# A change to a kernel

A Trainium2 kernel in raw Bass. Each change is traced through the code before it is run; then its result is given, and at the end why.

## The inputs

From the reference program:

~~~python
kernel_name = 'mk_macaron_d1_jaxref_r8_6b26a0'
_drawn_inputs = setup_inputs
def setup_inputs(seed: int=0):
    np.random.seed(seed)
    _w = jnp.asarray
    def _L0_attn_setup():
        import jax, jax.numpy as jnp
        import numpy as np
        HEADS = 8
        BLOCK = 32
        key = jax.random.key(seed)
        ks = jax.random.split(key, 4)
        b, n, d, f = (4, 512, 128, 128)
        x = jax.random.normal(ks[0], (b, n, d), dtype=jnp.float32)
        w_qkv = jax.random.normal(ks[1], (3 * d, d), dtype=jnp.float32) * d ** (-0.5)
        w_out = jax.random.normal(ks[2], (d, d), dtype=jnp.float32) * d ** (-0.5)
        b_out = jnp.zeros((d,), dtype=jnp.float32)
        proj = jax.random.normal(ks[3], (HEADS, d // HEADS, f), dtype=jnp.float32) * (d // HEADS) ** (-0.5)
        return {'x': x, 'w_qkv': w_qkv, 'w_out': w_out, 'b_out': b_out, 'proj': proj}
    _L0_attn_in = _L0_attn_setup()
    def _L0_ffn_setup():
        import jax, jax.numpy as jnp
        import numpy as np
        HIDDEN = 128
        INTER = 512
        key = jax.random.key(seed)
        k1, k2, k3, k4, k5 = jax.random.split(key, 5)
        hidden_states = jax.random.normal(k1, (4, 256, HIDDEN), dtype=jnp.float32)
        W1 = jax.random.normal(k2, (HIDDEN, INTER), dtype=jnp.float32) * (1.0 / np.sqrt(HIDDEN))
        b1 = jax.random.normal(k3, (INTER,), dtype=jnp.float32) * 0.02
        W2 = jax.random.normal(k4, (INTER, HIDDEN), dtype=jnp.float32) * (1.0 / np.sqrt(INTER))
        b2 = jax.random.normal(k5, (HIDDEN,), dtype=jnp.float32) * 0.02
        return {'hidden_states': hidden_states, 'W1': W1, 'b1': b1, 'W2': W2, 'b2': b2}
    _L0_ffn_in = _L0_ffn_setup()
    _d = {'L0_attn_x': _L0_attn_in['x'], 'L0_attn_w_qkv': _L0_attn_in['w_qkv'], 'L0_attn_w_out': _L0_attn_in['w_out'], 'L0_attn_b_out': _L0_attn_in['b_out'], 'L0_attn_proj': _L0_attn_in['proj'], 'L0_ffn_W1': _L0_ffn_in['W1'], 'L0_ffn_b1': _L0_ffn_in['b1'], 'L0_ffn_W2': _L0_ffn_in['W2'], 'L0_ffn_b2': _L0_ffn_in['b2']}
    _x0 = _d['L0_attn_x']
    _d['L0_attn_x'] = jax.random.normal(jax.random.fold_in(jax.random.key(seed), 1), (4, 512, 128), dtype=_x0.dtype)
    del _x0
    return _d
def setup_inputs(seed=0):
    import zlib
    import numpy as np
    out = dict(_drawn_inputs(seed))
    spreads = {'L0_attn_b_out': (0.0, 0.1)}
    factors = {'L0_attn_proj': 4.806, 'L0_ffn_b1': 5.173, 'L0_ffn_b2': 3.11}
    for name, (base, spread) in spreads.items():
        noise = np.random.default_rng([zlib.crc32(name.encode()), seed]).standard_normal(out[name].shape)
        drawn = base * np.exp(spread * noise) if base else spread * noise
        out[name] = jnp.asarray(drawn.astype(out[name].dtype))
    for name, factor in factors.items():
        out[name] = (out[name] * factor).astype(out[name].dtype)
    return out
~~~

## The kernel

This version passes the check below.

~~~python
from contextlib import ExitStack
import concourse.bass as bass
from concourse import mybir
F32 = mybir.dt.float32
F32R = mybir.dt.float32r
ALU = mybir.AluOpType
ACT = mybir.ActivationFunctionType
P = 128
D = 128
INTER = 512
NI = INTER // P
HEADS = 8
HD = D // HEADS
F = 128
BLOCK = 32
CHUNK = 512
NT = CHUNK // P
NB = P // BLOCK
VW = HD + 1
ROWS = 4 * HD
HALF = HEADS // 2
GROUP = 2
NG = HEADS // GROUP
FEAT_BUFS = 3
EPS = 1e-5
Z_EPS = 1e-8
def macaron_kernel(nc, x, w_qkv, w_out, b_out, proj, W1, b1, W2, b2, out):
    B, N, _ = x.shape
    NC = B * N // CHUNK
    x_chunks = x.rearrange("b n d -> (b n) d").rearrange("(c t p) d -> c p t d", p=P, t=NT)
    out_chunks = out.rearrange("b n d -> (b n) d").rearrange("(c t p) d -> c p t d", p=P, t=NT)
    with ExitStack() as ctx:
        def sb(name, shape, dt=F32):
            return ctx.enter_context(nc.sbuf_tensor(name, shape, dt))
        def sem(name):
            return ctx.enter_context(nc.semaphore(name))
        w1 = sb("w1", [P, INTER])
        w1_hi = sb("w1_hi", [P, INTER], F32R)
        w1_lo = sb("w1_lo", [P, INTER], F32R)
        w2 = sb("w2", [P, NI, D])
        wqkv_rows = sb("wqkv_rows", [P, 3, D])
        wqk_hi = sb("wqk_hi", [P, 2, D], F32R)
        wqk_lo = sb("wqk_lo", [P, 2, D], F32R)
        wv_hi = sb("wv_hi", [P, D], F32R)
        wv_lo = sb("wv_lo", [P, D], F32R)
        wout_rows = sb("wout_rows", [P, D])
        woutT = sb("woutT", [P, D])
        proj_rows = sb("proj_rows", [ROWS, HEADS, F])
        proj_round = sb("proj_round", [ROWS, HEADS, F], F32R)
        proj_packed = sb("proj_packed", [ROWS + 1, HEADS, F], F32R)
        bias_rows = sb("bias_rows", [NI + 1, D])
        bias_cols = sb("bias_cols", [P, NI + 1])
        bout_bc = sb("bout_bc", [P, D])
        ident = sb("ident", [P, P])
        minus_half = sb("minus_half", [P, NC * NT])
        minus_one = sb("minus_one", [P, 1])
        x_in = sb("x_in", [P, NC, NT, D])
        x1 = sb("x1", [P, NT, D])
        x1_bout = sb("x1_bout", [P, NT, D])
        x2 = sb("x2", [P, NT, D])
        x2_kept = sb("x2_kept", [P, NT, D])
        x3 = sb("x3", [P, NT, D])
        tiles = [NC * NT, NT, NT]
        stats = [sb(f"stats{k}", [P, tiles[k], 6]) for k in range(3)]
        gap = [sb(f"gap{k}", [P, tiles[k]]) for k in range(3)]
        gap_sq = [sb(f"gap_sq{k}", [P, tiles[k]]) for k in range(3)]
        both = [sb(f"both{k}", [P, tiles[k], 2]) for k in range(3)]
        spread = [sb(f"spread{k}", [P, tiles[k]]) for k in range(3)]
        mean = [sb(f"mean{k}", [P, tiles[k]]) for k in range(3)]
        var_eps = [sb(f"var_eps{k}", [P, tiles[k]]) for k in range(3)]
        rstd = [sb(f"rstd{k}", [P, tiles[k]]) for k in range(3)]
        xn = [sb(f"xn{k}", [P, tiles[k], D]) for k in range(3)]
        xnT_hi = [sb(f"xnT_hi{k}", [P, tiles[k] * P], F32R) for k in range(3)]
        xnT_lo = [sb(f"xnT_lo{k}", [P, tiles[k] * P], F32R) for k in range(3)]
        hidden = [sb(f"hidden{k}", [P, NI, CHUNK]) for k in range(2)]
        yT = [sb(f"yT{k}", [P, CHUNK]) for k in range(2)]
        qk_hi = sb("qk_hi", [P, 2, CHUNK], F32R)
        qk_lo = sb("qk_lo", [P, 2, CHUNK], F32R)
        qk_packed = sb("qk_packed", [ROWS + 1, HEADS, 2, CHUNK], F32R)
        expo = sb("expo", [P, 2, 2, CHUNK])
        feat = sb("feat", [P, FEAT_BUFS, 2, CHUNK])
        scores_sb = sb("scores_sb", [P, 2, GROUP, NT, BLOCK])
        v_blocks = sb("v_blocks", [P, NT, HEADS, NB, VW])
        z = sb("z", [P, 2, HALF, NB])
        z_inv = sb("z_inv", [P, 2, HALF, NB])
        attn = sb("attn", [P, NB, HEADS, HD])
        attnT = sb("attnT", [P, NT, NB, BLOCK])
        wide = [ctx.enter_context(nc.psum_tensor(f"wide{i}", [P, 2, CHUNK], F32)) for i in range(2)]
        S = ctx.enter_context(nc.psum_tensor("S", [P, CHUNK], F32))[:, :]
        O = ctx.enter_context(nc.psum_tensor("O", [P, CHUNK], F32))[:, :]
        X = [ctx.enter_context(nc.psum_tensor(f"X{i}", [P, CHUNK], F32))[:, :] for i in range(2)]
        w_loaded = [sem(f"w_loaded{i}") for i in range(7)]
        x_first = sem("x_first")
        x_rest = sem("x_rest")
        qk_moved = [sem(f"qk_moved{g}") for g in range(2)]
        stored = sem("stored")
        pool_set = sem("pool_set")
        w_act = sem("w_act")
        consts = sem("consts")
        w_turned = sem("w_turned")
        w_split = sem("w_split")
        turned = [sem(f"turned{k}") for k in range(3)]
        hidden_sum = [sem(f"hidden_sum{k}") for k in range(2)]
        y_sum = [sem(f"y_sum{k}") for k in range(2)]
        y_turned = [sem(f"y_turned{k}") for k in range(2)]
        qk_sum = sem("qk_sum")
        v_sum = sem("v_sum")
        t_sum = sem("t_sum")
        scored = sem("scored")
        mixed = sem("mixed")
        attn_turned = sem("attn_turned")
        out_sum = sem("out_sum")
        exp_done = sem("exp_done")
        scores_out = sem("scores_out")
        xn_hi = [sem(f"xn_hi{k}") for k in range(3)]
        hidden_ready = [sem(f"hidden_ready{k}") for k in range(2)]
        y_ready = [sem(f"y_ready{k}") for k in range(2)]
        q_hi_ready = sem("q_hi_ready")
        v_ready = sem("v_ready")
        attnT_ready = sem("attnT_ready")
        stat_part = [sem(f"stat_part{k}") for k in range(3)]
        xn_ready = [sem(f"xn_ready{k}") for k in range(3)]
        xn_lo = [sem(f"xn_lo{k}") for k in range(3)]
        feat_ready = sem("feat_ready")
        z_part = sem("z_part")
        attn_ready = sem("attn_ready")
        x1_ready = sem("x1_ready")
        x2_ready = sem("x2_ready")
        x3_ready = sem("x3_ready")
        k_hi_ready = sem("k_hi_ready")
        qk_lo_ready = sem("qk_lo_ready")
        rstd_ready = [sem(f"rstd_ready{k}") for k in range(3)]
        x1_bout_ready = sem("x1_bout_ready")
        x2_kept_ready = sem("x2_kept_ready")
        W_W1, W_QKV, W_BIAS, W_W2, W_PROJ, W_OUT, W_BOUT = range(7)
        def wait(eng, semaphore, count):
            if not isinstance(count, int) or count > 0:
                eng.wait_ge(semaphore, count)
        block = ctx.enter_context(nc.Block())
        def schedule(eng, step):
            step(0, ahead=True, ffn_b=False)
            with eng.Fori(1, NC - 1) as c:
                step(c, ahead=True, ffn_b=True)
            step(NC - 1, ahead=False, ffn_b=True)
        @block.sync
        def _(sp):
            def move_qk(c):
                def spread_rows(source, g, first):
                    heads = slice(g * HALF, (g + 1) * HALF)
                    for r in (first, first + 2 * HD):
                        sp.dma_start(qk_packed[r:r + HD, heads, :, :].bitcast(F32),
                                     source[g * HALF * HD:(g + 1) * HALF * HD, :, :].bitcast(F32)
                                     ).then_inc(qk_moved[g], 16)
                wait(sp, q_hi_ready, c + 1)
                wait(sp, k_hi_ready, c + 1)
                spread_rows(qk_hi, 0, 0)
                wait(sp, qk_lo_ready, 2 * c + 2)
                spread_rows(qk_lo, 0, HD)
                spread_rows(qk_hi, 1, 0)
                spread_rows(qk_lo, 1, HD)
            def store(c):
                wait(sp, x3_ready, c + 1)
                sp.dma_start(out_chunks[c], x3[:, :, :]).then_inc(stored, 16)
            def step(c, ahead, ffn_b):
                if ahead:
                    move_qk(c + 1)
                if ffn_b:
                    store(c - 1)
            sp.dma_start(x_in[:, 0, :, :], x_chunks[0]).then_inc(x_first, 16)
            sp.dma_start(w1[:, :], W1).then_inc(w_loaded[W_W1], 16)
            sp.dma_start(wqkv_rows[:, :, :], w_qkv.rearrange("(s r) d -> r s d", s=3)).then_inc(w_loaded[W_QKV], 16)
            sp.dma_start(w2[:, :, :], W2.rearrange("(i p) d -> p i d", p=P)).then_inc(w_loaded[W_W2], 16)
            for c in range(1, NC):
                sp.dma_start(x_in[:, c, :, :], x_chunks[c]).then_inc(x_rest, 16)
            move_qk(0)
            schedule(sp, step)
            store(NC - 1)
            sp.wait_ge(stored, 16 * NC)
        @block.tensor
        def _(pe):
            def turn_normed(k, c, bank):
                first = NT * c if k == 0 else 0
                for t in range(NT):
                    wait(pe, xn_ready[k], NT * c + t + 1)
                    mm = pe.transpose(bank[:, t * P:(t + 1) * P], xn[k][:, first + t, :], ident[:, :])
                mm.then_inc(turned[k], 1)
            def split_product(bank, w_hi, w_lo, k, tokens=slice(0, CHUNK)):
                pe.matmul(bank, w_hi, xnT_hi[k][:, tokens], start=True, stop=False)
                pe.matmul(bank, w_lo, xnT_hi[k][:, tokens], start=False, stop=False)
                return pe.matmul(bank, w_hi, xnT_lo[k][:, tokens], start=False, stop=True)
            def ffn_up(k, c, i, bank):
                cols = slice(i * P, (i + 1) * P)
                tokens = bass.ds(c * CHUNK, CHUNK) if k == 0 else slice(0, CHUNK)
                split_product(bank, w1_hi[:, cols], w1_lo[:, cols], 2 * k, tokens).then_inc(hidden_sum[k], 1)
            def ffn_down(k, c, i, bank):
                wait(pe, hidden_ready[k], NI * c + i + 1)
                mm = pe.matmul(bank, w2[:, i, :], hidden[k][:, i, :], start=(i == 0), stop=(i == NI - 1))
                if i == NI - 1:
                    mm.then_inc(y_sum[k], 1)
            def turn_y(k, c, bank):
                wait(pe, y_ready[k], c + 1)
                for t in range(NT):
                    mm = pe.transpose(bank[:, t * P:(t + 1) * P], yT[k][:, t * P:(t + 1) * P], ident[:, :])
                mm.then_inc(y_turned[k], 1)
            def qk_product(c):
                wait(pe, xn_hi[1], c + 1)
                wait(pe, xn_lo[1], c + 1)
                for s in range(2):
                    split_product(wide[0][:, s, :], wqk_hi[:, s, :], wqk_lo[:, s, :], 1).then_inc(qk_sum, 1)
            def v_product(c):
                for t in range(NT):
                    bank, tokens = wide[1][:, 0, t * D:(t + 1) * D], slice(t * P, (t + 1) * P)
                    pe.matmul(bank, xnT_hi[1][:, tokens], wv_hi[:, :], start=True, stop=False)
                    pe.matmul(bank, xnT_hi[1][:, tokens], wv_lo[:, :], start=False, stop=False)
                    mm = pe.matmul(bank, xnT_lo[1][:, tokens], wv_hi[:, :], start=False, stop=True)
                mm.then_inc(v_sum, 1)
            def feature_product(c, h):
                for s in range(2):
                    mm = pe.matmul(wide[h % 2][:, s, :], proj_packed[:, h, :], qk_packed[:, h, s, :],
                                   start=True, stop=True)
                mm.then_inc(t_sum, 1)
            def score(c, h):
                g = h // GROUP
                wait(pe, feat_ready, HEADS * c + h + 1)
                if h and h % GROUP == 0:
                    wait(pe, scores_out, NG * c + h // GROUP)
                for t in range(NT):
                    for j in range(NB):
                        tok = slice(t * P + j * BLOCK, t * P + (j + 1) * BLOCK)
                        col = ((h % GROUP) * NT + t) * BLOCK
                        mm = pe.matmul(S[j * BLOCK:(j + 1) * BLOCK, col:col + BLOCK],
                                       feat[:, h % FEAT_BUFS, 1, tok], feat[:, h % FEAT_BUFS, 0, tok],
                                       start=True, stop=True)
                mm.then_inc(scored, 1)
            def mix(c, g):
                wait(pe, scores_out, NG * c + g + 1)
                for hh in range(GROUP):
                    h = g * GROUP + hh
                    col = (h % (HALF)) * NB * VW
                    for t in range(NT):
                        mm = pe.matmul(O[t * BLOCK:(t + 1) * BLOCK, col:col + NB * VW],
                                       scores_sb[:, g % 2, hh, t, :],
                                       v_blocks[:, t, h, :, :].rearrange("p j w -> p (j w)"),
                                       start=True, stop=True)
                mm.then_inc(mixed, 1)
            def turn_attn(c, bank):
                wait(pe, attn_ready, 2 * c + 2)
                for j in range(NB):
                    mm = pe.transpose(bank[:, j * P:(j + 1) * P],
                                      attn[:, j, :, :].rearrange("p h d -> p (h d)"), ident[:, :])
                mm.then_inc(attn_turned, 1)
            def out_product(c, bank):
                wait(pe, attnT_ready, c + 1)
                for t in range(NT):
                    mm = pe.matmul(bank[:, t * D:(t + 1) * D],
                                   attnT[:, t, :, :].rearrange("p j q -> p (j q)"), woutT[:, :],
                                   start=True, stop=True)
                mm.then_inc(out_sum, 1)
            def step(c, ahead, ffn_b):
                wait(pe, qk_moved[0], 4 * 16 * (c + 1))
                feature_product(c, 0)
                wait(pe, v_ready, NB * (c + 1))
                feature_product(c, 1)
                if ffn_b:
                    turn_normed(2, c - 1, O)
                if ahead:
                    wait(pe, xn_lo[0], NC)
                    ffn_up(0, c + 1, 0, X[0])
                    ffn_up(0, c + 1, 1, X[1])
                    wait(pe, hidden_ready[0], NI * (c + 1) + 1)
                    ffn_up(0, c + 1, 2, X[0])
                wait(pe, feat_ready, HEADS * c + 1)
                feature_product(c, 2)
                score(c, 0)
                if ahead:
                    wait(pe, hidden_ready[0], NI * (c + 1) + 2)
                    ffn_up(0, c + 1, 3, X[1])
                wait(pe, feat_ready, HEADS * c + 2)
                feature_product(c, 3)
                score(c, 1)
                if ahead:
                    wait(pe, hidden_ready[0], NI * (c + 1) + 3)
                    ffn_down(0, c + 1, 0, X[0])
                    ffn_down(0, c + 1, 1, X[0])
                wait(pe, feat_ready, HEADS * c + 3)
                wait(pe, qk_moved[1], 4 * 16 * (c + 1))
                feature_product(c, 4)
                score(c, 2)
                if ffn_b:
                    wait(pe, xn_lo[2], c)
                mix(c, 0)
                if ahead:
                    ffn_down(0, c + 1, 2, X[0])
                    ffn_down(0, c + 1, 3, X[0])
                wait(pe, feat_ready, HEADS * c + 4)
                feature_product(c, 5)
                score(c, 3)
                if ahead:
                    turn_y(0, c + 1, X[1])
                wait(pe, feat_ready, HEADS * c + 5)
                feature_product(c, 6)
                score(c, 4)
                mix(c, 1)
                if ffn_b:
                    ffn_up(1, c - 1, 0, X[0])
                wait(pe, feat_ready, HEADS * c + 6)
                feature_product(c, 7)
                score(c, 5)
                if ffn_b:
                    if ahead:
                        wait(pe, x1_ready, c + 2)
                    ffn_up(1, c - 1, 1, X[1])
                score(c, 6)
                if ffn_b:
                    wait(pe, hidden_ready[1], NI * (c - 1) + 1)
                    ffn_up(1, c - 1, 2, X[0])
                    wait(pe, hidden_ready[1], NI * (c - 1) + 2)
                if ahead:
                    if not ffn_b:
                        wait(pe, x1_ready, c + 2)
                    turn_normed(1, c + 1, X[1])
                wait(pe, attn_ready, 2 * c + 1)
                mix(c, 2)
                score(c, 7)
                mix(c, 3)
                if ahead:
                    wait(pe, feat_ready, HEADS * c + 7)
                    qk_product(c + 1)
                if ffn_b:
                    wait(pe, hidden_ready[1], NI * (c - 1) + 3)
                    ffn_up(1, c - 1, 3, X[0])
                turn_attn(c, X[1])
                if ffn_b:
                    wait(pe, hidden_ready[1], NI * c)
                    ffn_down(1, c - 1, 0, X[0])
                out_product(c, O)
                if ffn_b:
                    ffn_down(1, c - 1, 1, X[0])
                if ahead:
                    wait(pe, feat_ready, HEADS * c + 8)
                    v_product(c + 1)
                if ffn_b:
                    ffn_down(1, c - 1, 2, X[0])
                    ffn_down(1, c - 1, 3, X[0])
                    turn_y(1, c - 1, S)
            pe.wait_ge(consts, 1)
            pe.wait_ge(w_loaded[W_BIAS], 32)
            pe.transpose(S[:, 0:NI + 1], bias_rows[:, :], ident[0:NI + 1, 0:NI + 1]).then_inc(w_turned, 1)
            turn_normed(0, 0, X[1])
            pe.wait_ge(w_loaded[W_QKV], 16)
            for s in range(3):
                pe.transpose(wide[1][:, 0, s * D:(s + 1) * D], wqkv_rows[:, s, :], ident[:, :])
            pe.wait_ge(w_loaded[W_OUT], 16)
            pe.transpose(wide[1][:, 0, 3 * D:4 * D], wout_rows[:, :], ident[:, :]).then_inc(w_turned, 1)
            pe.wait_ge(w_split, 2)
            pe.wait_ge(w_loaded[W_W2], 16)
            wait(pe, xn_lo[0], 1)
            for i in range(NI):
                if i >= 2:
                    wait(pe, hidden_ready[0], i - 1)
                ffn_up(0, 0, i, X[i % 2])
            for c in range(1, NC):
                turn_normed(0, c, wide[0][:, c % 2, :] if c < 3 else O)
            wait(pe, hidden_ready[0], 3)
            for i in range(NI):
                ffn_down(0, 0, i, X[0])
            turn_y(0, 0, X[1])
            wait(pe, x1_ready, 1)
            turn_normed(1, 0, X[1])
            pe.wait_ge(w_split, 9)
            pe.wait_ge(xn_lo[0], NC)
            qk_product(0)
            v_product(0)
            pe.wait_ge(w_split, 12)
            pe.wait_ge(consts, 7)
            schedule(pe, step)
            turn_normed(2, NC - 1, O)
            pe.wait_ge(xn_lo[2], NC)
            ffn_up(1, NC - 1, 0, wide[0][:, 0, :])
            ffn_up(1, NC - 1, 1, wide[0][:, 1, :])
            ffn_up(1, NC - 1, 2, wide[1][:, 0, :])
            ffn_up(1, NC - 1, 3, wide[1][:, 1, :])
            for i in range(NI):
                ffn_down(1, NC - 1, i, X[0])
            turn_y(1, NC - 1, X[1])
        @block.scalar
        def _(act):
            def normed_hi(k, c, bank):
                wait(act, turned[k], c + 1)
                tokens = slice(c * CHUNK, (c + 1) * CHUNK) if k == 0 else slice(0, CHUNK)
                nc.scalar.copy(xnT_hi[k][:, tokens], bank).then_inc(xn_hi[k], 1)
            def relu(k, c, i, bank):
                wait(act, hidden_sum[k], NI * c + i + 1)
                nc.scalar.activation(hidden[k][:, i, :], bank, ACT.Relu,
                                     bias=bias_cols[:, i:i + 1]).then_inc(hidden_ready[k], 1)
            def y_out(k, c, bank):
                wait(act, y_sum[k], c + 1)
                nc.scalar.activation(yT[k][:, :], bank, ACT.Identity, bias=bias_cols[:, NI:NI + 1],
                                     scale=0.5).then_inc(y_ready[k], 1)
            def exp(c, h):
                wait(act, t_sum, HEADS * c + h + 1)
                wait(act, feat_ready, HEADS * c + h - 1)
                nc.scalar.activation(expo[:, h % 2, :, :], wide[h % 2][:, :, :], ACT.Exp,
                                     bias=minus_one[:, 0:1]).then_inc(exp_done, 1)
            def scores_copy(c, g):
                wait(act, scored, HEADS * c + GROUP * (g + 1))
                wait(act, mixed, NG * c + g - 1)
                nc.scalar.copy(scores_sb[:, g % 2, :, :, :].rearrange("p h t q -> p (h t q)"),
                               S[:, 0:GROUP * NT * BLOCK]).then_inc(scores_out, 1)
            def q_hi_copy(c):
                wait(act, qk_sum, 2 * c + 1)
                for g in range(2):
                    wait(act, qk_moved[g], 4 * 16 * c)
                nc.scalar.copy(qk_hi[:, 0, :], wide[0][:, 0, :]).then_inc(q_hi_ready, 1)
            def v_copy(c):
                wait(act, v_sum, c + 1)
                wait(act, mixed, NG * c)
                for j in range(NB):
                    rows = slice(j * BLOCK, (j + 1) * BLOCK)
                    nc.scalar.copy(v_blocks[rows, :, :, j, 0:HD].rearrange("p t h d -> p (t h) d"),
                                   wide[1][rows, 0, :].rearrange("p (th d) -> p th d", d=HD)).then_inc(v_ready, 1)
            def attn_copy(c):
                wait(act, attn_turned, c + 1)
                wait(act, out_sum, c)
                nc.scalar.copy(attnT[:, :, :, :].rearrange("p t j q -> p j t q"),
                               X[1].rearrange("p (j t q) -> p j t q", j=NB, t=NT)).then_inc(attnT_ready, 1)
            def step(c, ahead, ffn_b):
                exp(c, 0)
                exp(c, 1)
                if ffn_b:
                    normed_hi(2, c - 1, O)
                if ahead:
                    relu(0, c + 1, 0, X[0])
                    relu(0, c + 1, 1, X[1])
                exp(c, 2)
                if ahead:
                    relu(0, c + 1, 2, X[0])
                exp(c, 3)
                if ahead:
                    relu(0, c + 1, 3, X[1])
                scores_copy(c, 0)
                exp(c, 4)
                if ahead:
                    y_out(0, c + 1, X[0])
                exp(c, 5)
                scores_copy(c, 1)
                exp(c, 6)
                if ffn_b:
                    relu(1, c - 1, 0, X[0])
                exp(c, 7)
                scores_copy(c, 2)
                if ffn_b:
                    relu(1, c - 1, 1, X[1])
                    relu(1, c - 1, 2, X[0])
                if ahead:
                    normed_hi(1, c + 1, X[1])
                scores_copy(c, 3)
                if ahead:
                    q_hi_copy(c + 1)
                if ffn_b:
                    relu(1, c - 1, 3, X[0])
                attn_copy(c)
                if ahead:
                    v_copy(c + 1)
                if ffn_b:
                    y_out(1, c - 1, X[0])
            act.dma_start(bias_rows[0:NI, :], b1.rearrange("(i p) -> i p", p=P)).then_inc(w_loaded[W_BIAS], 16)
            act.dma_start(bias_rows[NI:NI + 1, :], b2.rearrange("(a d) -> a d", a=1)).then_inc(w_loaded[W_BIAS], 16)
            act.dma_start(wout_rows[:, :], w_out).then_inc(w_loaded[W_OUT], 16)
            for r in range(0, ROWS, HD):
                act.dma_start(proj_rows[r:r + HD, :, :], proj.rearrange("h d f -> d h f")).then_inc(w_loaded[W_PROJ], 16)
            act.dma_start(bout_bc[:, :], b_out.rearrange("(a d) -> a d", a=1).broadcast_to([P, D])).then_inc(w_loaded[W_BOUT], 16)
            act.wait_ge(w_turned, 1)
            nc.scalar.copy(bias_cols[:, 0:NI], S[:, 0:NI])
            nc.scalar.mul(bias_cols[:, NI:NI + 1], S[:, NI:NI + 1], 0.5).then_inc(w_act, 1)
            normed_hi(0, 0, X[1])
            act.wait_ge(w_act, 1)
            for i in range(NI):
                relu(0, 0, i, X[i % 2])
            for c in range(1, NC):
                normed_hi(0, c, wide[0][:, c % 2, :] if c < 3 else O)
            y_out(0, 0, X[0])
            normed_hi(1, 0, X[1])
            q_hi_copy(0)
            act.wait_ge(consts, 7)
            v_copy(0)
            schedule(act, step)
            normed_hi(2, NC - 1, O)
            for i in range(NI):
                relu(1, NC - 1, i, wide[i // 2][:, i % 2, :])
            y_out(1, NC - 1, X[0])
        @block.vector
        def _(dve):
            def norm_stats(k, n, src, tiles=slice(0, NT)):
                base = 4 * n
                for t in range(tiles.stop - tiles.start):
                    bn = nc.vector.bn_stats(stats[k][:, tiles.start + t, :], src[:, t, :])
                bn.then_inc(stat_part[k], 1)
                even, odd = stats[k][:, tiles, 0:3], stats[k][:, tiles, 3:6]
                wait(dve, stat_part[k], base + 1)
                nc.vector.tensor_tensor(gap[k][:, tiles], even[:, :, 1], odd[:, :, 1], ALU.subtract)
                nc.vector.tensor_tensor(both[k][:, tiles, :], even[:, :, 1:3], odd[:, :, 1:3], ALU.add).then_inc(stat_part[k], 1)
                wait(dve, stat_part[k], base + 2)
                nc.vector.tensor_tensor(gap_sq[k][:, tiles], gap[k][:, tiles], gap[k][:, tiles], ALU.mult)
                nc.vector.tensor_scalar(mean[k][:, tiles], both[k][:, tiles, 0], 0.5, None, ALU.mult)
                nc.vector.tensor_scalar(spread[k][:, tiles], both[k][:, tiles, 1], 1.0 / D, EPS, ALU.mult, ALU.add).then_inc(stat_part[k], 1)
                wait(dve, stat_part[k], base + 3)
                nc.vector.scalar_tensor_tensor(out=var_eps[k][:, tiles], in0=gap_sq[k][:, tiles], scalar=0.25,
                                               in1=spread[k][:, tiles], op0=ALU.mult, op1=ALU.add).then_inc(stat_part[k], 1)
            def norm_apply(k, n, src, tiles=slice(0, NT)):
                wait(dve, rstd_ready[k], n + 1)
                for t in range(tiles.start, tiles.stop):
                    nc.vector.tensor_scalar(xn[k][:, t, :], src[:, t - tiles.start, :], mean[k][:, t:t + 1],
                                            rstd[k][:, t:t + 1], ALU.subtract, ALU.mult).then_inc(xn_ready[k], 1)
            def normed_lo(k, c, bank):
                tokens = slice(c * CHUNK, (c + 1) * CHUNK) if k == 0 else slice(0, CHUNK)
                wait(dve, xn_hi[k], c + 1)
                nc.vector.tensor_tensor(xnT_lo[k][:, tokens], bank, xnT_hi[k][:, tokens].bitcast(F32),
                                        ALU.subtract).then_inc(xn_lo[k], 1)
            def feature(c, h):
                wait(dve, exp_done, HEADS * c + h + 1)
                wait(dve, scored, HEADS * c + h + 1 - FEAT_BUFS if h >= FEAT_BUFS else HEADS * c)
                nc.vector.scalar_tensor_tensor(
                    out=feat[:, h % FEAT_BUFS, :, :], in0=expo[:, h % 2, :, :], scalar=1.0,
                    in1=wide[h % 2][:, :, :], op0=ALU.min, op1=ALU.max).then_inc(feat_ready, 1)
            def divide(c, half):
                n = HALF
                sums = O[:, 0:n * NB * VW].rearrange("p (h j w) -> p h j w", h=n, j=NB)
                wait(dve, mixed, NG * c + 2 * (half + 1))
                nc.vector.tensor_scalar(z[:, half, :, :], sums[:, :, :, HD], Z_EPS, None,
                                        ALU.add).then_inc(z_part, 1)
                wait(dve, z_part, 4 * c + 2 * half + 1)
                nc.vector.reciprocal(z_inv[:, half, :, :], z[:, half, :, :]).then_inc(z_part, 1)
                wait(dve, z_part, 4 * c + 2 * half + 2)
                wait(dve, attn_turned, c)
                nc.vector.tensor_tensor(
                    attn[:, :, n * half:n * (half + 1), :].rearrange("p j h d -> p h j d"),
                    sums[:, :, :, 0:HD],
                    z_inv[:, half, :, :].rearrange("p h (j a) -> p h j a", a=1).broadcast_to([P, n, NB, HD]),
                    ALU.mult).then_inc(attn_ready, 1)
            def step(c, ahead, ffn_b):
                if ffn_b:
                    norm_apply(2, c - 1, x2)
                feature(c, 0)
                feature(c, 1)
                if ffn_b:
                    normed_lo(2, c - 1, O)
                for h in range(2, 5):
                    feature(c, h)
                if ahead:
                    ffn_a_residual(c + 1)
                feature(c, 5)
                if ahead:
                    norm_stats(1, c + 1, x1)
                feature(c, 6)
                divide(c, 0)
                if ahead:
                    norm_apply(1, c + 1, x1)
                feature(c, 7)
                if ahead:
                    normed_lo(1, c + 1, X[1])
                divide(c, 1)
                if ahead:
                    qk_parts(c + 1)
                wait(dve, out_sum, c + 1)
                wait(dve, x1_bout_ready, c + 1)
                if ffn_b:
                    wait(dve, x2_kept_ready, c)
                add_residual(x2, x1_bout, O, x2_ready)
                wait(dve, x2_ready, c + 1)
                norm_stats(2, c, x2)
                if ffn_b:
                    wait(dve, y_turned[1], c)
                    if not ahead:
                        wait(dve, stored, 16 * (c - 1))
                    add_residual(x3, x2_kept, S, x3_ready)
            def ffn_a_residual(c):
                wait(dve, y_turned[0], c + 1)
                wait(dve, x1_bout_ready, c)
                add_residual(x1, x_in[:, c, :, :], X[1], x1_ready)
                wait(dve, x1_ready, c + 1)
            def add_residual(dst, src, bank, ready):
                nc.vector.tensor_tensor(dst[:, :, :], src[:, :, :], bank.rearrange("p (t d) -> p t d", d=D),
                                        ALU.add).then_inc(ready, 1)
            def qk_parts(c):
                wait(dve, qk_sum, 2 * c + 2)
                for g in range(2):
                    wait(dve, qk_moved[g], 4 * 16 * c)
                nc.vector.tensor_copy(qk_hi[:, 1, :], wide[0][:, 1, :]).then_inc(k_hi_ready, 1)
                for s, ready in ((0, q_hi_ready), (1, k_hi_ready)):
                    wait(dve, ready, c + 1)
                    nc.vector.tensor_tensor(qk_lo[:, s, :], wide[0][:, s, :], qk_hi[:, s, :].bitcast(F32),
                                            ALU.subtract).then_inc(qk_lo_ready, 1)
            dve.wait_ge(x_first, 16)
            norm_stats(0, 0, x_in[:, 0, :, :])
            dve.wait_ge(w_loaded[W_W1], 16)
            nc.vector.tensor_copy(w1_hi[:, :], w1[:, :]).then_inc(w_split, 1)
            dve.wait_ge(w_split, 1)
            nc.vector.tensor_tensor(w1_lo[:, :], w1[:, :], w1_hi[:, :].bitcast(F32), ALU.subtract).then_inc(w_split, 1)
            norm_apply(0, 0, x_in[:, 0, :, :])
            normed_lo(0, 0, X[1])
            dve.wait_ge(w_turned, 2)
            turned_w = wide[1][:, 0, :].rearrange("p (s c) -> p s c", c=D)
            for s in range(2):
                nc.vector.tensor_copy(wqk_hi[:, s, :].rearrange("p (g d h) -> p g d h", g=2, h=HALF),
                                      turned_w[:, s, :].rearrange("p (g h d) -> p g d h", g=2, h=HALF)).then_inc(w_split, 1)
            nc.vector.tensor_copy(wv_hi[:, :], turned_w[:, 2, :]).then_inc(w_split, 1)
            dve.wait_ge(w_split, 5)
            for s in range(2):
                nc.vector.tensor_tensor(wqk_lo[:, s, :].rearrange("p (g d h) -> p g d h", g=2, h=HALF),
                                        turned_w[:, s, :].rearrange("p (g h d) -> p g d h", g=2, h=HALF),
                                        wqk_hi[:, s, :].rearrange("p (g d h) -> p g d h", g=2, h=HALF).bitcast(F32),
                                        ALU.subtract).then_inc(w_split, 1)
            nc.vector.tensor_tensor(wv_lo[:, :], turned_w[:, 2, :], wv_hi[:, :].bitcast(F32),
                                    ALU.subtract).then_inc(w_split, 1)
            nc.vector.tensor_copy(woutT[:, :], turned_w[:, 3, :]).then_inc(w_split, 1)
            dve.wait_ge(w_loaded[W_PROJ], 16 * 4)
            nc.vector.tensor_copy(proj_round[:, :, :], proj_rows[:, :, :]).then_inc(w_split, 1)
            nc.vector.tensor_copy(proj_packed[0:2 * HD, :, :], proj_rows[0:2 * HD, :, :]).then_inc(w_split, 1)
            dve.wait_ge(w_split, 10)
            nc.vector.tensor_tensor(proj_packed[2 * HD:ROWS, :, :], proj_rows[2 * HD:ROWS, :, :],
                                    proj_round[2 * HD:ROWS, :, :].bitcast(F32), ALU.subtract).then_inc(w_split, 1)
            dve.wait_ge(x_rest, 16 * (NC - 1))
            others = slice(NT, NC * NT)
            norm_stats(0, 1, x_in[:, 1:, :, :].rearrange("p c t d -> p (c t) d"), others)
            norm_apply(0, 1, x_in[:, 1:, :, :].rearrange("p c t d -> p (c t) d"), others)
            for c in range(1, NC):
                normed_lo(0, c, wide[0][:, c % 2, :] if c < 3 else O)
            ffn_a_residual(0)
            norm_stats(1, 0, x1)
            norm_apply(1, 0, x1)
            normed_lo(1, 0, X[1])
            qk_parts(0)
            schedule(dve, step)
            norm_apply(2, NC - 1, x2)
            normed_lo(2, NC - 1, O)
            dve.wait_ge(y_turned[1], NC)
            dve.wait_ge(x2_kept_ready, NC)
            dve.wait_ge(stored, 16 * (NC - 1))
            add_residual(x3, x2_kept, X[1], x3_ready)
        @block.gpsimd
        def _(pool):
            def reciprocal_root(k, n, tiles=slice(0, NT)):
                wait(pool, stat_part[k], 4 * (n + 1))
                nc.gpsimd.tensor_tensor(rstd[k][:, tiles], var_eps[k][:, tiles], minus_half[:, tiles], ALU.pow).then_inc(rstd_ready[k], 1)
            def add_bout(c):
                wait(pool, x1_ready, c + 1)
                wait(pool, x2_ready, c)
                nc.gpsimd.tensor_tensor(x1_bout[:, :, :], x1[:, :, :],
                                        bout_bc[:, :].rearrange("p (a d) -> p a d", a=1).broadcast_to([P, NT, D]),
                                        ALU.add).then_inc(x1_bout_ready, 1)
            def keep_x2(c):
                nc.gpsimd.tensor_copy(x2_kept[:, :, :], x2[:, :, :]).then_inc(x2_kept_ready, 1)
            def step(c, ahead, ffn_b):
                if ffn_b:
                    keep_x2(c - 1)
                if ahead:
                    reciprocal_root(1, c + 1)
                reciprocal_root(2, c)
                if ahead:
                    add_bout(c + 1)
                if ffn_b:
                    wait(pool, stored, 16 * c)
            nc.gpsimd.memset(minus_half[:, :], -0.5).then_inc(pool_set, 1)
            nc.gpsimd.memset(ident[:, :], 0.0).then_inc(pool_set, 1)
            pool.wait_ge(pool_set, 2)
            nc.gpsimd.affine_select(out=ident[:, :], in_=ident[:, :], compare_op=ALU.not_equal, fill=1.0,
                                    base=0, pattern=[[-1, P]], channel_multiplier=1).then_inc(consts, 1)
            reciprocal_root(0, 0)
            nc.gpsimd.memset(minus_one[:, :], -1.0).then_inc(pool_set, 1)
            pool.wait_ge(pool_set, 3)
            nc.gpsimd.memset(proj_packed[ROWS:ROWS + 1, :, :].bitcast(F32), 1.0)
            nc.gpsimd.memset(qk_packed[ROWS:ROWS + 1, :, :, :].bitcast(F32), 1.0).then_inc(consts, 1)
            pool.wait_ge(consts, 2)
            nc.gpsimd.memset(v_blocks[:, :, :, :, :], 0.0).then_inc(consts, 1)
            pool.wait_ge(consts, 3)
            for j in range(NB):
                nc.gpsimd.memset(v_blocks[j * BLOCK:(j + 1) * BLOCK, :, :, j, HD:VW], 1.0).then_inc(consts, 1)
                pool.wait_ge(consts, 4 + j)
            pool.wait_ge(w_loaded[W_BOUT], 16)
            reciprocal_root(0, 1, slice(NT, NC * NT))
            reciprocal_root(1, 0)
            add_bout(0)
            schedule(pool, step)
            keep_x2(NC - 1)
_INS = ['L0_attn_x', 'L0_attn_w_qkv', 'L0_attn_w_out', 'L0_attn_b_out', 'L0_attn_proj',
        'L0_ffn_W1', 'L0_ffn_b1', 'L0_ffn_W2', 'L0_ffn_b2']
def kernel(**inputs):
    import numpy as _np
    import concourse.bacc as _bacc
    from concourse import mybir as _mybir
    from concourse.bass_utils import run_bass_kernel_spmd as _run
    nc = _bacc.Bacc("TRN2", target_bir_lowering=False, num_devices=1)
    arrays, args = {}, []
    for name in _INS:
        a = _np.ascontiguousarray(inputs[name])
        arrays[f"in_{name}_dram"] = a
        args.append(nc.dram_tensor(f"in_{name}_dram", a.shape, _mybir.dt.from_np(a.dtype), kind="ExternalInput").ap())
    shape = inputs['L0_attn_x'].shape
    args.append(nc.dram_tensor("out_0_dram", shape, _mybir.dt.from_np(_np.dtype("float32")), kind="ExternalOutput").ap())
    macaron_kernel(nc, *args)
    r = _run(nc, [arrays], core_ids=[0])
    return r.results[0]["out_0_dram"]
~~~

## The check

Each version is built for the chip and then run in the instruction-level simulator with its race detector on. The run must end, and the outputs must be finite and agree with the reference within bounds. A version can fail by a data race, a semaphore race, a deadlock, NaN or inf, wrong values, a read of memory that it has not written, or a refusal by the build. The simulator fills memory that was never written with NaN and refuses most reads of bytes that still belong to an earlier tile. The race detector takes semaphore waits and drains, with what follows from them, as order. Queue order serves between TensorE's matmuls and transposes, except in the row-tile case below; on another engine it does not order a compute instruction's write after an earlier compute instruction's read, whatever the distance. It also counts as data races, when nothing orders them, two engines on one PSUM bank and 32-partition quadrant, reads included; two matmuls from different row tiles of one tiling mode into one bank and quadrant; and two Pool instructions in which different Q7 cores both read or both write the same 16 partitions, the cores being counted from each operand's start partition. A wait on an engine's compute instruction covers its earlier compute instructions. Most reads of SBUF or PSUM bytes last written under another tensor's name are refused, padding included.

## Change 1, to the kernel above

~~~diff
--- before.py
+++ after.py
@@ -219,6 +219,11 @@
                     mm = pe.matmul(wide[h % 2][:, s, :], proj_packed[:, h, :], qk_packed[:, h, s, :],
                                    start=True, stop=True)
                 mm.then_inc(t_sum, 1)
+            def first_features(c):
+                wait(pe, qk_moved[0], 4 * 16 * (c + 1))
+                feature_product(c, 0)
+                wait(pe, v_ready, NB * (c + 1))
+                feature_product(c, 1)
             def score(c, h):
                 g = h // GROUP
                 wait(pe, feat_ready, HEADS * c + h + 1)
@@ -257,10 +262,6 @@
                                    start=True, stop=True)
                 mm.then_inc(out_sum, 1)
             def step(c, ahead, ffn_b):
-                wait(pe, qk_moved[0], 4 * 16 * (c + 1))
-                feature_product(c, 0)
-                wait(pe, v_ready, NB * (c + 1))
-                feature_product(c, 1)
                 if ffn_b:
                     turn_normed(2, c - 1, O)
                 if ahead:
@@ -286,9 +287,6 @@
                 wait(pe, qk_moved[1], 4 * 16 * (c + 1))
                 feature_product(c, 4)
                 score(c, 2)
-                if ffn_b:
-                    wait(pe, xn_lo[2], c)
-                mix(c, 0)
                 if ahead:
                     ffn_down(0, c + 1, 2, X[0])
                     ffn_down(0, c + 1, 3, X[0])
@@ -297,6 +295,9 @@
                 score(c, 3)
                 if ahead:
                     turn_y(0, c + 1, X[1])
+                if ffn_b:
+                    wait(pe, xn_lo[2], c)
+                mix(c, 0)
                 wait(pe, feat_ready, HEADS * c + 5)
                 feature_product(c, 6)
                 score(c, 4)
@@ -312,33 +313,35 @@
                     ffn_up(1, c - 1, 1, X[1])
                 score(c, 6)
                 if ffn_b:
-                    wait(pe, hidden_ready[1], NI * (c - 1) + 1)
-                    ffn_up(1, c - 1, 2, X[0])
                     wait(pe, hidden_ready[1], NI * (c - 1) + 2)
                 if ahead:
                     if not ffn_b:
                         wait(pe, x1_ready, c + 2)
                     turn_normed(1, c + 1, X[1])
+                if ffn_b:
+                    ffn_up(1, c - 1, 2, X[0])
+                score(c, 7)
+                if ahead:
+                    wait(pe, feat_ready, HEADS * c + 7)
+                    qk_product(c + 1)
                 wait(pe, attn_ready, 2 * c + 1)
                 mix(c, 2)
-                score(c, 7)
-                mix(c, 3)
-                if ahead:
-                    wait(pe, feat_ready, HEADS * c + 7)
-                    qk_product(c + 1)
                 if ffn_b:
                     wait(pe, hidden_ready[1], NI * (c - 1) + 3)
                     ffn_up(1, c - 1, 3, X[0])
-                turn_attn(c, X[1])
+                if ahead:
+                    wait(pe, feat_ready, HEADS * c + 8)
+                    v_product(c + 1)
+                mix(c, 3)
                 if ffn_b:
                     wait(pe, hidden_ready[1], NI * c)
                     ffn_down(1, c - 1, 0, X[0])
+                turn_attn(c, X[1])
+                if ffn_b:
+                    ffn_down(1, c - 1, 1, X[0])
                 out_product(c, O)
-                if ffn_b:
-                    ffn_down(1, c - 1, 1, X[0])
-                if ahead:
-                    wait(pe, feat_ready, HEADS * c + 8)
-                    v_product(c + 1)
+                if ahead:
+                    first_features(c + 1)
                 if ffn_b:
                     ffn_down(1, c - 1, 2, X[0])
                     ffn_down(1, c - 1, 3, X[0])
@@ -373,6 +376,7 @@
             v_product(0)
             pe.wait_ge(w_split, 12)
             pe.wait_ge(consts, 7)
+            first_features(0)
             schedule(pe, step)
             turn_normed(2, NC - 1, O)
             pe.wait_ge(xn_lo[2], NC)
@@ -425,8 +429,6 @@
                 nc.scalar.copy(attnT[:, :, :, :].rearrange("p t j q -> p j t q"),
                                X[1].rearrange("p (j t q) -> p j t q", j=NB, t=NT)).then_inc(attnT_ready, 1)
             def step(c, ahead, ffn_b):
-                exp(c, 0)
-                exp(c, 1)
                 if ffn_b:
                     normed_hi(2, c - 1, O)
                 if ahead:
@@ -451,17 +453,21 @@
                 scores_copy(c, 2)
                 if ffn_b:
                     relu(1, c - 1, 1, X[1])
+                if ahead:
+                    normed_hi(1, c + 1, X[1])
+                if ffn_b:
                     relu(1, c - 1, 2, X[0])
-                if ahead:
-                    normed_hi(1, c + 1, X[1])
                 scores_copy(c, 3)
                 if ahead:
                     q_hi_copy(c + 1)
                 if ffn_b:
                     relu(1, c - 1, 3, X[0])
+                if ahead:
+                    v_copy(c + 1)
                 attn_copy(c)
                 if ahead:
-                    v_copy(c + 1)
+                    exp(c + 1, 0)
+                    exp(c + 1, 1)
                 if ffn_b:
                     y_out(1, c - 1, X[0])
             act.dma_start(bias_rows[0:NI, :], b1.rearrange("(i p) -> i p", p=P)).then_inc(w_loaded[W_BIAS], 16)
@@ -484,6 +490,8 @@
             q_hi_copy(0)
             act.wait_ge(consts, 7)
             v_copy(0)
+            exp(0, 0)
+            exp(0, 1)
             schedule(act, step)
             normed_hi(2, NC - 1, O)
             for i in range(NI):
@@ -539,9 +547,6 @@
                     z_inv[:, half, :, :].rearrange("p h (j a) -> p h j a", a=1).broadcast_to([P, n, NB, HD]),
                     ALU.mult).then_inc(attn_ready, 1)
             def step(c, ahead, ffn_b):
-                if ffn_b:
-                    norm_apply(2, c - 1, x2)
-                feature(c, 0)
                 feature(c, 1)
                 if ffn_b:
                     normed_lo(2, c - 1, O)
@@ -553,15 +558,15 @@
                 if ahead:
                     norm_stats(1, c + 1, x1)
                 feature(c, 6)
-                divide(c, 0)
                 if ahead:
                     norm_apply(1, c + 1, x1)
                 feature(c, 7)
                 if ahead:
                     normed_lo(1, c + 1, X[1])
+                divide(c, 0)
+                if ahead:
+                    qk_parts(c + 1)
                 divide(c, 1)
-                if ahead:
-                    qk_parts(c + 1)
                 wait(dve, out_sum, c + 1)
                 wait(dve, x1_bout_ready, c + 1)
                 if ffn_b:
@@ -569,6 +574,9 @@
                 add_residual(x2, x1_bout, O, x2_ready)
                 wait(dve, x2_ready, c + 1)
                 norm_stats(2, c, x2)
+                if ahead:
+                    feature(c + 1, 0)
+                norm_apply(2, c, x2)
                 if ffn_b:
                     wait(dve, y_turned[1], c)
                     if not ahead:
@@ -631,8 +639,8 @@
             norm_apply(1, 0, x1)
             normed_lo(1, 0, X[1])
             qk_parts(0)
+            feature(0, 0)
             schedule(dve, step)
-            norm_apply(2, NC - 1, x2)
             normed_lo(2, NC - 1, O)
             dve.wait_ge(y_turned[1], NC)
             dve.wait_ge(x2_kept_ready, NC)
~~~

### Trace

1. Hunks in order.
   - PE: new `first_features(c)` holds the `qk_moved[0]` and `v_ready` waits and features 0 and 1. It leaves the step head, runs before `schedule`, and later runs near the step tail for c+1 (wide0, wide1).
   - PE: `mix(c,0)` (O) moves behind `turn_y(0)`. `ffn_up(1,c-1,2)` (X0) goes behind `turn_normed(1)`. `score(c,7)` and `qk_product` (wide0) precede `mix(c,2)`. `v_product` (wide1) precedes `mix(c,3)`. `turn_attn` (X1) and `ffn_down` change places.
   - ACT: exps 0 and 1 move to the tail; `normed_hi(1)` precedes relu 2; `v_copy` precedes `attn_copy`.
   - DVE: `feature(c+1,0)` and `norm_apply(2,c)` move ahead of the x3 residual, which reads S. `divide(c,0)` follows `normed_lo(1)`. `qk_parts` lies between the divides. The prologue gains `feature(0,0)`, and `norm_apply` leaves the epilogue.

2. Constants: 4*512/512 gives NC=4, so the steps are 0, then 1 and 2 in the loop, then 3. PSUM: wide0, wide1, S, O, X0 and X1 use 2+2+1+1+1+1 = 8 banks, unchanged.

3. Does the prologue stall? PE `first_features(0)` waits for `qk_moved[0]` 64 (the SP moves, fed by q_hi, k_hi and qk_lo) and `v_ready` 4 (`v_copy(0)`). ACT then runs `exp(0,0)` on `t_sum` 1. DVE `feature(0,0)` waits for `exp_done` 1. None of these needs a later instruction of its own engine, so the prologue proceeds.

4. Is there a cycle in a middle step, c=1?
   - `score(1,7)` needs `feat_ready` 16. `feature(1,7)` now precedes the divides and needs only exp 7.
   - `qk_product(2)` needs `xn_lo[1]` 3, from `normed_lo(1,2)`, directly after `feature(1,7)`.
   - `mix(1,2)` needs `attn_ready` 3: `divide(1,0)` needs `mixed` 6, and PE issued `mix(1,1)` earlier.
   - `qk_parts(2)` needs `q_hi_ready` 3. ACT `scores_copy(1,3)` before it needs `scored` 16 and `mixed` 6, both already produced.
   - `v_copy(2)` needs `v_sum` 3 and `mixed` 8. PE issues `v_product(2)` and `mix(1,3)` before `turn_attn`, and `mix(1,3)` needs only `scores_out` 8.
   - `norm_apply(2,1)` needs `rstd_ready[2]` 2. Pool reaches that before its `stored` wait.
   - The x3 residual needs `y_turned[1]` 1: `y_out(1,0)` sits behind `exp(2,1)`, whose feature product PE issues before `turn_y`. No cycle appears.

5. wide0 and wide1: can a new writer hit a reader? `qk_product(c+1)` follows `feat_ready` 8c+7, so `feature(c,6)` has left wide0. `v_product(c+1)` follows 8c+8, so `feature(c,7)` has left wide1. `first_features(c+1)` overwrites wide0 after `qk_moved[0]`, which follows `qk_lo_ready`, `q_hi_ready` and `k_hi_ready`. Its second product waits for `v_ready`, after the ACT reads of wide1. All closed by waits.

6. expo and feat: `exp(c+1,0)` waits for `feat_ready` 8c+7, the reader of expo slot 0. `exp(c+1,1)` waits for 8c+8. `feature(c+1,0)` waits for `scored` 8(c+1), so feat slot 0 is free.

7. X1 and X0: `turn_normed(1,c+1,X[1])` follows `hidden_ready[1]` NI*(c-1)+2, so relu 1 has read X1; that same count covers relu 0 before `ffn_up(1,c-1,2,X[0])`. `turn_attn` waits for `attn_ready` 2c+2, and DVE's `normed_lo(1,c+1)` precedes that divide. The ACT read of X1 is covered through `xn_hi[1]` in `qk_product`.

8. O: `mix(c,0)` still waits for `xn_lo[2]` c, and `mix(c,2)` for the first divide. `out_product` follows the second divide through `turn_attn`. `turn_normed(2,c-1,O)` waits for `xn_ready[2]`, produced after the x2 residual read O. Closed.

9. S: the reader is `add_residual(x3, x2_kept, S, x3_ready)` in DVE's step c. The next writer is `score(c+1,0)`, and for h=0 the clause `if h and h % GROUP == 0` adds no `scores_out` wait. Which wait puts that write after the read? Before the change, `feature(c+1,0)` came behind the residual in DVE order, so `feat_ready` 8(c+1)+1 covered the read. Now the tail reads `norm_stats`, `feature(c + 1, 0)`, `norm_apply(2, c, x2)`, then the x3 residual.
   - c=0: no x3 residual, so `score(1,0)` is harmless.
   - c=1: `turn_y(1,0,S)` writes S; DVE reads it after `y_turned[1]` 1. `feature(2,0)` raises `feat_ready` to 17 before this read is even issued. PE goes on to step 2 and reaches `score(2,0)`, whose wait is exactly 17.
   - c=2: the same with 25, a write by `score(3,0)`.

10. Could another PE wait between `turn_y(1,0,S)` and `score(2,0)` close it? The list for step 2:
   - `turn_normed(2,1,O)` waits for `xn_ready[2]` 5 to 8, from `norm_apply(2,1)`, also ahead of the residual.
   - `wait(pe, xn_lo[0], NC)` was met in the prologue.
   - `hidden_ready[0]` 13 comes from ACT `relu(0,3,0)`. ACT before it ran `y_out(1,0)` and `normed_hi(2,1,O)`, whose waits are on PE counts; its preceding exps waited for `feat_ready` 15 and 16. None depends on x3.
   - `feature_product(2,2)` waits for `feat_ready` 17 only.

   `feature(2,1)`, the first DVE increment behind the read, is demanded only at count 18, before `feature_product(2,3)`, after `score(2,0)`. `x3_ready` is waited for by SP alone. The read and the write stay unordered.

11. Overlap: the score writes all four quadrants of S, columns 0 to 127; the residual reads all 512 columns on 128 partitions. The bytes overlap, and PE and DVE share bank and quadrants. The Trainium skill's PSUM page says the hardware neither arbitrates nor stalls such access, and that a collision can return wrong data.

12. Other moved state: x2 is rewritten only after `x2_kept_ready`, and xn2 after `xn_hi[2]`, downstream of its transposes. x3 in the loop is guarded by Pool's `stored` wait ahead of `keep_x2`. Nothing fails in steps 0 or 1.

13. Weighing: no deadlock was found, and no semaphore gained a second producer. The missing order on S holds on every schedule, first at `score(2,0)` against step 1's x3 residual. Forecast: a data race report on S, ahead of any comparison of values.

Verdict before the run: it fails with a data race (chance of passing: 4 in 100).

### Result

The version failed with a data race.

~~~text
PsumBankConflict: PSUM bank conflict (core 0): PE WRITE(S) and the earlier DVE READ(S) both use PSUM bank 4, partitions 0-31, and nothing orders them: the earlier instruction is DVE instruction #178 and engine PE is only synchronized with DVE instructions through #177.
Prior Instruction I-1834 : DVE TensorTensor wait:S[y_turned1]>=R[DVE_DVE_schedule_fori_1677_i_snap_1680] out=[dt.float32@x3_set:[[512, 128], [1, 512]]] in=[dt.float32@x2_kept_set:[[512, 128], [1, 512]], dt.float32@S_set:[[512, 128], [1, 512]]] op=AluOpType.add  update:S[x3_ready]++1
Current Instruction I-562 :  PE Matmult wait:S[feat_ready]>=R[PE_tmp_556] out=[dt.float32@S_set:[[512, 32], [1, 32]]] in=[dt.float32@feat_set:[[3072, 128], [1, 32]], dt.float32@feat_set+512:[[3072, 128], [1, 32]]] start_tensor_calc=True stop_tensor_calc=True tile_size=(128, 32) tile_position=(0, 0) 
~~~

## Trying a fix

Steps 9 and 10 found this fault: DVE #178 is the `x3` residual reading S, and I-562 is a `score(c, 0)` matmul whose `feat_ready` wait reaches only #177. `feature(c, 1)` is the next feature after that read, so its count supplies the missing order.

~~~diff
--- before.py
+++ after.py
@@ -273,4 +273,5 @@
                 wait(pe, feat_ready, HEADS * c + 1)
                 feature_product(c, 2)
+                wait(pe, feat_ready, HEADS * c + 2)
                 score(c, 0)
                 if ahead:
~~~

`feat_ready` 8c+2 comes from `feature(c, 1)`, which DVE issues after step c-1's residual, so the S read ends before `score(c, 0)` writes. The new risk is a deadlock: `feature(c, 1)` needs `exp(c, 1)`, whose product is issued earlier, and the residual needs `y_turned[1]` from the previous tail, so no cycle forms. No count changes. A second fault hidden in steps 2 or 3 remains possible, but the moved reads of O, X0 and X1 recount as ordered. Chance of passing: 90 in 100.

The patched version passed the check.

The pass confirms the added wait cures the race, with no other fault the check reports; it was not run on a chip. One tie is false: "reaches only #177". That `feat_ready` count reaches `feature(c, 0)`; #177, just before the residual, is by code `norm_apply`, through `xn_ready[2]`. The wait also holds `score(c, 0)` behind `feature(c, 1)`, more than the read of `S` needs, and does so in steps 0 and 1 too, where no residual came before.

## Why change 1 failed

Two engines on one PSUM bank and quadrant need an order; the check's rules and the Trainium skill's PSUM page say so. Before the change `norm_apply(2, c - 1, x2)` and `feature(c, 0)` both stood behind the residual, so `xn_ready[2]` and `feat_ready` each covered its read of `S`. A colliding read can return wrong data, so the output of a run on a chip could be wrong whenever the two overlap.

The trace in hindsight. Step 9 decided it, by asking which wait puts `score(c+1,0)` after the residual's read of `S`; step 10 finished it by searching PE's other waits before `score(2,0)`. One clause of step 4 is false: `feature(1,7)` does not need only exp 7, since it also waits for `scored` 13, from `score(1,4)`. PE issues that score earlier, so the finding of no cycle stands. The message confirms the engines, the shared bank and the missing order, but names no loop trip. The patched version's pass settles, for the checker, that the other moved work on wide0, wide1, X0, X1 and O brings no race or deadlock.

To carry over. When an instruction whose increment another engine awaits is moved ahead of a read or write on its own queue, check whether any order is left between that access and the other engine's next conflicting one, which in PSUM means any access to the same bank and quadrant; here `feature(c + 1, 0)` and `norm_apply(2, c, x2)` had each covered the residual's read of `S` though they touch neither `S` nor x3, and both were moved.
